# A change to a kernel

A Trainium2 kernel in raw Bass. Each change is traced through the code before it is run; then its result is given, and at the end why.

## The inputs

The reference program's inputs, by name, type and shape:

~~~text
L0_attn_x: float32 [2, 2048, 512]
L0_attn_q_w: float32 [512, 512]
L0_attn_k_w: float32 [32, 512]
L0_attn_v_w: float32 [32, 512]
L0_attn_o_w: float32 [512, 512]
L0_ffn_router_logits: float32 [512, 8]
L0_ffn_gating_einsum: float32 [8, 2, 512, 512]
L0_ffn_linear: float32 [8, 512, 512]
L0_ffn_per_expert_scale: float32 [8]
L0_ffn_router_scale: float32 [512]
L1_attn_W_in: float32 [512, 1536]
L1_attn_b_in: float32 [1536]
L1_attn_W_out: float32 [512, 512]
L1_attn_b_out: float32 [512]
L1_attn_gamma: float32 [512]
L1_attn_beta: float32 [512]
L1_ffn_gate_w: float32 [1408, 512]
L1_ffn_up_w: float32 [1408, 512]
L1_ffn_down_w: float32 [512, 1408]
L1_ffn_gate_s: float32 [1408]
L1_ffn_up_s: float32 [1408]
L1_ffn_down_s: float32 [512]
~~~

## The kernel

This version passes the check below. Parts that the changes do not touch are left out, as marked.

~~~python
from contextlib import ExitStack
import concourse.bass as bass
from concourse import mybir
F32 = mybir.dt.float32
F32R = mybir.dt.float32r
I32 = mybir.dt.int32
U32 = mybir.dt.uint32
ALU = mybir.AluOpType
ACT = mybir.ActivationFunctionType
AX = mybir.AxisListType
P = 128
B, S, D = 2, 2048, 512
T = B * S
NT = T // P
DC = D // P
E, H = 8, 512
# ... lines 17 to 20 left out
HEADS, HD = 16, 32
INTER = 1408
IC = INTER // P
# ... lines 24 to 28 left out
class Memory:
# ... lines 30 to 33 left out
    def sb(self, name, shape, dt=F32):
        return self.ctx.enter_context(self.nc.sbuf_tensor(f"{self.stage}_{name}", shape, dt))
    def ps(self, name, shape, dt=F32):
        return self.ctx.enter_context(self.nc.psum_tensor(f"{self.stage}_{name}_ps", shape, dt))
    def sem(self, name):
        handle = self.nc.alloc_semaphore(f"{self.stage}_{name}_sem")
        self.sems_held.append(handle)
# ... lines 41 to 45 left out
    def sems(self, name, n):
        return [self.sem(f"{name}{k}") for k in range(n)]
# ... lines 48 to 64 left out
def setup_stage(nc, const):
    with ExitStack() as ctx:
        mem = Memory(nc, ctx, "setup")
# ... lines 68 to 70 left out
        def _(pool):
            pool.memset(const["ident"][:], 0.0).then_inc(filled, 1)
            pool.memset(const["before"][:], 1.0).then_inc(filled, 1)
            pool.memset(const["ones"][:], 1.0).then_inc(filled, 1)
# ... lines 75 to 81 left out
def routing_stage(nc, stage, const, x, scale, logits_w, expert_scale, w_experts, box, yn, plan):
    with ExitStack() as ctx:
        mem = Memory(nc, ctx, stage)
# ... lines 85 to 106 left out
        both = lgT[:, (4 + 2 * TOPK) * W:(5 + 2 * TOPK) * W, :].rearrange("p w (e t) -> p (w e) t", t=NT)
# ... lines 108 to 131 left out
        x_in, y_st, raw_in = mem.sems("x_in", NX), mem.sems("y_st", NX), mem.sems("raw_in", WPIECES)
        whi_rdy, neg_rdy, wlo_in, next_in = mem.sem("whi_rdy"), mem.sem("neg_rdy"), mem.sems("wlo_in", 2), mem.sem("next_in")
# ... lines 134 to 141 left out
        def piece(buf, n):
            return buf[:, n * WPIECE:(n + 1) * WPIECE]
        @block.sync
        def _(sp):
# ... lines 146 to 159 left out
            for n in range(2 * WPIECES):
                arrived = raw_in[n] if n < WPIECES else next_in
                sp.dma_start(piece(box["lo"], n).bitcast(F32), w_experts[n // WPIECES, :, n % WPIECES, :]).then_inc(arrived, 16)
# ... lines 163 to 166 left out
        def _(pool):
# ... lines 168 to 193 left out
            for n in range(WPIECES):
                pool.wait_ge(neg_rdy, n + 1)
                pool.dma_start(piece(box["lo"], n).bitcast(F32), box["raw"][:, n % 2, :], accum_op=ALU.add).then_inc(wlo_in[n % 2], 16)
# ... lines 197 to 199 left out
        def _(act):
# ... lines 201 to 203 left out
            def step(t, k, i, last):
# ... lines 205 to 207 left out
                act.activation(yT[:, k % 2, :], tr[:, k % 2, :], ACT.Copy).then_inc(yT_rdy, 1)
                if not (isinstance(t, int) and t == 0):
                    keep(t - 1, (k - 1) % 2)
            def keep(t, k):
                act.wait_ge(lgT_rdy, t + 1)
                act.activation(lgT[0:E, bass.ds(t, 1), :], lgT_ps[k].unsqueeze(1), ACT.Copy).then_inc(lgT_kept, 1)
# ... lines 214 to 220 left out
            for n in range(WPIECES):
                act.wait_ge(raw_in[n], 16)
                act.activation(piece(box["hi"], n), piece(box["lo"], n).bitcast(F32), ACT.Copy).then_inc(whi_rdy, 1)
# ... lines 224 to 226 left out
                act.activation(box["raw"][:, n % 2, :], piece(box["hi"], n).bitcast(F32), ACT.Copy, scale=-1.0).then_inc(neg_rdy, 1)
        @block.tensor
        def _(pe):
# ... lines 230 to 262 left out
            for h, es in enumerate(halves):
                pe.matmul(count_ps[:, es], totals[:, h, :], inside[:], start=True, stop=True, skip_group_check=True)
                ins = pe.matmul(pre_ps[:, es, :], totals[:, h, :], within[:], start=False, stop=True, skip_group_check=True)
            ins.then_inc(ranked, 1)
            pe.wait_ge(tab_rdy, 4)
            for c in range(5):
                ins = pe.matmul(tab_ps[:, c, :], tabf[0:SLOT_TILES, c:c + 1], const["ident"][0:SLOT_TILES, 0:SLOT_TILES], start=True, stop=True, skip_group_check=True)
# ... lines 270 to 277 left out
        def _(dve):
# ... lines 279 to 298 left out
            def step(t, k, i, last):
                ahead = not (last and k == NX - 1)
# ... lines 301 to 305 left out
                dve.reciprocal(rstd[:, bass.ds(t, 1)], sd[:, bass.ds(t, 1)]).then_inc(rstd_rdy, 1)
# ... lines 307 to 320 left out
            then(dve.reciprocal(small["rr"][:], small["msd"][:]))
# ... lines 322 to 326 left out
            def best(values, top, at, onehot):
# ... lines 328 to 330 left out
                then(dve.tensor_reduce(at[:], wide["cand"][:], AX.X, ALU.min))
                then(dve.tensor_tensor(onehot[:], spread(at[:], E), spread(iota_e[:], NT, 1), ALU.is_equal))
# ... lines 333 to 355 left out
            dve.tensor_copy(plan["slot"][:].rearrange("p k t -> p (k t)"), slotf[:])
# ... lines 357 to 384 left out
            for row, column in enumerate((2, 3, 1, 4)):
# ... lines 386 to 388 left out
            then(dve.reciprocal(share[:, 0, :], small["den"][:]))
# ... lines 390 to 393 left out
def expert_stage(nc, stage, const, yn, ys, w_experts, box, plan):
    with ExitStack() as ctx:
        mem = Memory(nc, ctx, stage)
        w_hi, w_lo, raw = box["hi"], box["lo"], box["raw"]
        AHEAD = 4
# ... lines 399 to 409 left out
        at = mem.ps("at", [P, 2, H])
        dn = mem.ps("dn", [P, 2, D])
        raw_in, w_rdy, hi_w = mem.sems("raw_in", 2), mem.sem("w_rdy"), mem.sem("hi_w")
        rows_rdy, x_in, st, hi_next = mem.sem("rows_rdy"), mem.sems("x_in", AHEAD), mem.sems("st", 2), mem.sem("hi_next")
# ... lines 414 to 420 left out
        def _(pool):
# ... lines 422 to 431 left out
            def load(e, n):
                pool.dma_start(raw[:, n % 2, :], w_experts[bass.ds(e, 1), :, n, :].rearrange("a p m -> (a p) m")).then_inc(raw_in[n % 2], 16)
            def refill(j, e):
                with pool.If(e > 0):
                    off = pool.value_load(plan["next"][0:1, 2, bass.ds(j, 1)], min_val=0, max_val=WPIECES * WPIECE)
                    after = pool.value_load(plan["next"][0:1, 1, bass.ds(j, 1)], min_val=0, max_val=E - 1)
                    read = pool.value_load(plan["next"][0:1, 3, bass.ds(j, 1)], min_val=0, max_val=E - 3)
                    pool.wait_ge(dn_rdy, j + 3 - LAG)
                    for n in range(WPIECES):
                        pool.wait_ge(raw_in[n % 2], read * (16 * WPIECES // 2) + 16 * (n // 2 + 1))
                        part = bass.ds(off + n * WPIECE, WPIECE)
                        pool.tensor_tensor(w_hi[:, part], raw[:, n % 2, :], const["ones"][:, 0:1].to_broadcast([P, WPIECE]), ALU.mult).then_inc(hi_w, 1)
                        pool.wait_ge(hi_w, read * WPIECES + (n + 1))
                        pool.tensor_tensor(w_lo[:, part], raw[:, n % 2, :], w_hi[:, part].bitcast(F32), ALU.subtract).then_inc(w_rdy, 1)
# ... lines 446 to 448 left out
                        else:
                            load(after, n + 2 - WPIECES)
# ... lines 451 to 455 left out
            for n in range(WPIECES):
                part = slice((WPIECES + n) * WPIECE, (WPIECES + n + 1) * WPIECE)
                raw_part = w_lo[:, part].bitcast(F32)
                pool.tensor_tensor(w_hi[:, part], raw_part, const["ones"][:, 0:1].to_broadcast([P, WPIECE]), ALU.mult).then_inc(hi_next, 1)
# ... lines 460 to 471 left out
        def _(sp):
            sp.sem_inc(st[0], 16)
            sp.sem_inc(st[1], 16)
            def step(j, k, i, last):
# ... lines 476 to 481 left out
        def _(pe):
            warm(pe, const, tr[:, 0, 0:P], 10)
            used = pe.value_load(plan["used"][0:1, 0:1], min_val=FULL, max_val=NTL)
            def where_used(j, matmuls, done):
                if isinstance(j, int) and j >= FULL:
                    with pe.If(used > j):
                        matmuls()
                    with pe.Else():
                        pe.sem_inc(done, 1)
# ... lines 491 to 499 left out
            def up(j, k):
# ... lines 501 to 505 left out
                def matmuls():
                    for c in range(DC):
                        xh, xl = x_hi[:, k, c * P:(c + 1) * P], x_lo[:, k, c * P:(c + 1) * P]
                        for n, (a, w) in enumerate(((xh, w_hi), (xh, w_lo), (xl, w_hi))):
# ... lines 510 to 514 left out
            def turn_act(j, k):
                pe.wait_ge(ac_rdy, j + 2)
                pe.wait_ge(alo_rdy, j + 1)
                for c in range(DC):
                    ins = pe.transpose(at[:, k, c * P:(c + 1) * P], ac[:, k, c * P:(c + 1) * P], const["ident"][:])
                ins.then_inc(at_rdy, 1)
            def down(j, k):
                off = pe.value_load(plan["tile"][0:1, 1, bass.ds(j, 1)], min_val=0, max_val=WPIECES * WPIECE)
                pe.wait_ge(alo_rdy, j + 3)
                def matmuls():
                    for c in range(DC):
                        ah, al = a_hi[:, k, c * P:(c + 1) * P], a_lo[:, k, c * P:(c + 1) * P]
                        for n, (a, w) in enumerate(((ah, w_hi), (ah, w_lo), (al, w_hi))):
# ... lines 528 to 556 left out
        def _(act):
            def x_part(j, k):
                act.wait_ge(tr_rdy, j + 1)
                act.activation(x_hi[:, k, :], tr[:, k, :], ACT.Copy).then_inc(xhi_rdy, 1)
# ... lines 561 to 563 left out
            def a_part(j, k):
                act.wait_ge(at_rdy, j + 1)
                act.activation(a_hi[:, k, :], at[:, k, :], ACT.Copy).then_inc(ahi_rdy, 1)
            def out(j, k, i):
                act.wait_ge(dn_rdy, j + 3)
                act.wait_ge(st[k], 16 * (i + 1))
                act.activation(ob[:, k, :], dn[:, k, :], ACT.Copy).then_inc(ob_rdy, 1)
# ... lines 571 to 587 left out
        def _(dve):
# ... lines 589 to 594 left out
            def a_part(j, k):
                dve.wait_ge(ahi_rdy, j + 1)
                dve.tensor_tensor(a_lo[:, k, :], at[:, k, :], a_hi[:, k, :].bitcast(F32), ALU.subtract).then_inc(alo_rdy, 1)
# ... lines 598 to 610 left out
class Front:
    def __init__(self, mem, const, x, nx, ny, joined=None, x_new=None, ng=2):
        self.const, self.x, self.nx, self.ny, self.joined, self.x_to, self.ng = const, x, nx, ny, joined, x_new, ng
# ... lines 614 to 620 left out
        self.x_in = mem.sems("x_in", nx)
        (self.bn_rdy, self.mv_rdy, self.sd_rdy, self.rstd_rdy, self.y_rdy, self.tr_rdy, self.hi_rdy, self.lo_rdy) = (
            mem.sem(n) for n in ("bn_rdy", "mv_rdy", "sd_rdy", "rstd_rdy", "y_rdy", "tr_rdy", "hi_rdy", "lo_rdy"))
        if joined:
            self.gb = mem.sb("gb", [P, ng, TOPK, D])
            self.g_in = mem.sems("g_in", ng)
            self.x_st = mem.sems("x_st", nx)
# ... lines 628 to 643 left out
    def gather(self, pool, begin=0, end=NT):
        ys, plan = self.joined
        for t in range(begin, end):
            if t >= self.ng:
                pool.wait_ge(self.x_rdy, t - self.ng + 1)
            for k in range(TOPK):
                pool.indirect_dma_start(
                    self.gb[:, t % self.ng, k, :], None, ys, bass.IndirectOffsetOnAxis(ap=plan["slot"][:, k, t:t + 1], axis=0),
# ... lines 652 to 666 left out
    def first(self, dve):
# ... lines 668 to 670 left out
    def normalise(self, dve, t, k, i, ky, ahead):
# ... lines 672 to 678 left out
        dve.reciprocal(self.rstd[:, k % 2:k % 2 + 1], self.sd[:, k % 2:k % 2 + 1]).then_inc(self.rstd_rdy, 1)
# ... lines 680 to 695 left out
    def hi(self, act, t, k, to):
        act.wait_ge(self.tr_rdy, t + 1)
        act.activation(to, self.tr[:, k % 2, :].rearrange("p (c m) -> p c m", c=DC), ACT.Copy).then_inc(self.hi_rdy, 1)
    def lo(self, dve, t, k, to, hi):
        dve.wait_ge(self.hi_rdy, t + 1)
        dve.tensor_tensor(to, self.tr[:, k % 2, :].rearrange("p (c m) -> p c m", c=DC), hi.bitcast(F32), ALU.subtract).then_inc(self.lo_rdy, 1)
# ... lines 702 to 706 left out
def projection_stage(nc, stage, const, x, x_new, joined, q_w, k_w, v_w, q_parts, kst, v, spare):
    with ExitStack() as ctx:
        mem = Memory(nc, ctx, stage)
        ys, plan = joined
        NQ = HEADS * HD
        NG, QC = NT // GA, NQ // P
        NX, NGB, NY, NQB = 8, 6, 2, 4
        AHEAD = GA
# ... lines 715 to 723 left out
        wkv_hi, wkv_lo = mem.sb("wkv_hi", [P, DC, 4 * HD], F32R), mem.sb("wkv_lo", [P, DC, 4 * HD], F32R)
        q_hi, q_lo = mem.sb("q_hi", [P, NQB, QW], F32R), mem.sb("q_lo", [P, NQB, QW], F32R)
        vT = mem.sb("vT", [HD, QW])
# ... lines 727 to 729 left out
        v_ps = mem.ps("v", [P, GA, HD])
# ... lines 731 to 734 left out
        w_in, x_in, g_in, x_st, q_st = (mem.sems(n, k) for n, k in (("w_in", DC), ("x_in", NX), ("g_in", NGB), ("x_st", NX), ("q_st", NQB)))
# ... lines 736 to 739 left out
        def _(sp):
# ... lines 741 to 749 left out
            def query(s):
                g, m, k = s // QC, s % QC, s % NQB
                sp.wait_ge(sm["qlo_rdy"], s + 1)
                for n, part in enumerate((q_hi, q_lo)):
# ... lines 754 to 756 left out
            for n in range(3):
                sp.dma_start(raw_kv[:, :, n * HD:(n + 1) * HD], k_w).then_inc(sm["kv_in"], 16)
            sp.dma_start(raw_kv[:, :, 3 * HD:], v_w).then_inc(sm["kv_in"], 16)
# ... lines 760 to 781 left out
        def _(pool):
            def gather(t):
                if t >= NGB:
                    pool.wait_ge(sm["x_rdy"], t - NGB + 1)
                for k in range(TOPK):
                    pool.indirect_dma_start(
                        gb[:, t % NGB, k, :], None, ys, bass.IndirectOffsetOnAxis(ap=plan["slot"][:, k, t:t + 1], axis=0),
# ... lines 789 to 796 left out
        def _(pe):
# ... lines 798 to 804 left out
            def keys_values(g):
# ... lines 806 to 812 left out
                for c in range(DC):
                    for n, (a, b) in enumerate(products((wkv_hi[:, c, :], wkv_lo[:, c, :]), (y_hi[:, g2, c, :], y_lo[:, g2, c, :]))):
                        ins = pe.matmul(kv_ps[:], a, b, start=(c == 0 and n == 0), stop=(c == DC - 1 and n == 2))
                ins.then_inc(sm["kv_rdy"], 1)
            def query(s):
# ... lines 818 to 820 left out
                for c in range(DC):
# ... lines 822 to 824 left out
                    for n, (a, b) in enumerate(products(wq, (y_hi[:, g2, c, :], y_lo[:, g2, c, :]))):
                        ins = pe.matmul(q_ps[:, s % 2, :], a, b, start=(c == 0 and n == 0), stop=(c == DC - 1 and n == 2))
                ins.then_inc(sm["q_rdy"], 1)
            def values(g):
# ... lines 829 to 831 left out
                for j in range(GA):
                    ins = pe.transpose(v_ps[:, j, :], vT[:, j * P:(j + 1) * P], const["ident"][0:HD, 0:HD])
# ... lines 834 to 846 left out
        def _(act):
# ... lines 848 to 857 left out
            def high(t):
# ... lines 859 to 861 left out
                act.activation(tile_of(y_hi, t), tr[:, t % 2, :].rearrange("p (c m) -> p c m", c=DC), ACT.Copy).then_inc(sm["hi_rdy"], 1)
            def weights_kv():
                act.wait_ge(sm["kv_in"], 64)
                act.activation(wkv_hi[:], raw_kv, ACT.Copy).then_inc(sm["kvhi_rdy"], 1)
            def weights_q(c):
                act.wait_ge(w_in[c], 16)
                act.activation(wq_hi[:, c, :], raw_q[:, c, :], ACT.Copy).then_inc(sm["qwhi_rdy"], 1)
            def keys_values(g):
                act.wait_ge(sm["kv_rdy"], g + 1)
                act.activation(kst[0:3 * HD, g * QW:(g + 1) * QW], kv_ps[0:3 * HD, :], ACT.Copy).then_inc(sm["khi_rdy"], 1)
                if g:
                    act.wait_ge(sm["v_rdy"], g)
                act.activation(vT[:], kv_ps[3 * HD:, :], ACT.Copy).then_inc(sm["vT_rdy"], 1)
            def values(g):
                act.wait_ge(sm["v_rdy"], g + 1)
                act.activation(v[:, g * GA:(g + 1) * GA, :], v_ps[:], ACT.Copy).then_inc(sm["v_kept"], 1)
            def query(s):
# ... lines 879 to 882 left out
                act.activation(q_hi[:, k, :], q_ps[:, s % 2, :], ACT.Copy).then_inc(sm["qhi_rdy"], 1)
# ... lines 884 to 919 left out
        def _(dve):
# ... lines 921 to 932 left out
            def scales(t):
# ... lines 934 to 937 left out
                dve.reciprocal(rs[:, k:k + 1], sd[:, k:k + 1]).then_inc(sm["rs_rdy"], 1)
# ... lines 939 to 949 left out
            def keys(g):
                dve.wait_ge(sm["khi_rdy"], g + 1)
                kl = kst[HD:2 * HD, g * QW:(g + 1) * QW]
                dve.tensor_tensor(kl, kv_ps[HD:2 * HD, :], kl.bitcast(F32), ALU.subtract).then_inc(sm["klo_rdy"], 1)
# ... lines 954 to 983 left out
                if s + AHEAD + 3 < NT:
                    front(s + AHEAD + 3)
                if s + AHEAD + 2 < NT:
                    scales(s + AHEAD + 2)
                if s + AHEAD < NT:
                    low(s + AHEAD)
                if s % QC == 1:
                    keys(s // QC)
                if s:
                    query(s - 1)
            query(NT - 1)
QT = S // P
HALF = HEADS // 2
UNITS = 2 * QT
BATCH = 4
SBANKS, MBANKS = 3, 4
LEAD = 24
# ... lines 1001 to 1009 stand in the diff
def attention_stage(nc, stage, const, q_parts, kst, v, attn, o_w, w_hi, w_lo):
    with ExitStack() as ctx:
# ... lines 1012 to 1031 stand in the diff
                                 "p_rdy", "pv_rdy", "pair_rdy", "sum_rdy", "inv_rdy", "o_rdy",
                                 "vals_kept", "sums_kept"))
        block = ctx.enter_context(nc.Block())
        N = B * QT
        HALVES = 2 * N
        BATCHES = N * UNITS // BATCH
# ... lines 1038 to 1044 stand in the diff
            return half if at == 0 and i == 3 and 0 <= half < HALVES else None
        am_use = []
        for c in range(-LEAD // BATCH, BATCHES):
            for i in range(2 * BATCH):
                if 2 * (c * BATCH + LEAD) + i < PIECES_ALL:
                    am_use.append(("max", 2 * (c * BATCH + LEAD) + i))
# ... lines 1051 to 1066 stand in the diff
                n, h = divmod(x, 2)
                k = n % 2
                for r, part in enumerate((0, 0, 1)):
                    src = q_parts[part, h * HALF * HD:(h + 1) * HALF * HD, n * P:(n + 1) * P].rearrange("(h d) q -> d h q", d=HD)
                    sp.dma_start(qst[r * HD:(r + 1) * HD, k, h * HALF:(h + 1) * HALF, :].bitcast(F32), src).then_inc(q_in[k][h], 16)
            def maxima(x):
                n, h = divmod(x, 2)
                sp.wait_ge(mT_kept, x + 1)
                for part in range(2):
                    row = KROWS + part
                    sp.dma_start(qst[row:row + 1, n % 2, h * HALF:(h + 1) * HALF, :].bitcast(F32),
                                 mT[part * HALF:(part + 1) * HALF, :]).then_inc(m_in[h], 16)
            for x in range(4):
                load(x)
            for c in range(DC):
                sp.dma_start(raw[:, c, :], o_w[:, c, :]).then_inc(w_in, 16)
            maxima(0)
            for x in range(HALVES):
                if x + 1 < HALVES:
                    maxima(x + 1)
                if x + 4 < HALVES:
# ... lines 1088 to 1090 left out
        def _(pe):
# ... lines 1092 to 1098 left out
            def score(s):
                half, r = divmod(s, HPIECES)
                n, h = divmod(half, 2)
                kt, g = divmod(r, 2)
# ... lines 1103 to 1105 left out
                hh = h * HALF + g * 4
                o = (n // QT) * S + kt * P
                pe.matmul(sc[:, s % SBANKS, :], kst[0:KROWS + 2, o:o + P], qst[0:KROWS + 2, n % 2, hh:hh + 4, :],
                          start=True, stop=True).then_inc(s_rdy, 1)
            def maxi(a):
                half, r = divmod(a, HPIECES)
                n, h = divmod(half, 2)
                hd, block = divmod(r, KBLOCKS)
                if r == 0:
                    pe.wait_ge(q_in[n % 2][h], (n // 2) * 48 + 48)
                bank = am_bank(("max", a))
                o = (n // QT) * S + block * 4 * P
                pe.matmul(am[:, bank, :], qst[0:KROWS, n % 2, h * HALF + hd, :], kst[0:KROWS, o:o + 4 * P],
                          start=True, stop=True).then_inc(am_rdy, 1)
            def turn(half):
                pe.wait_ge(ms_rdy, half + 1)
                bank = am_bank(("turn", half))
                pe.transpose(am[0:2 * HALF, bank, 0:P], msplit[:].rearrange("p s h -> p (s h)").bitcast(F32),
                             const["ident"][:]).then_inc(mT_rdy, 1)
            def values(u):
                half, kt = divmod(u, QT)
                n = half // 2
                pe.wait_ge(p_rdy, SBANKS + 2 * u + 2)
                for j in range(4):
# ... lines 1130 to 1146 stand in the diff
                        score(s)
                for i in range(2 * BATCH):
                    a, s = 2 * (c * BATCH + LEAD) + i, 2 * c * BATCH + SBANKS + i
                    if a < PIECES_ALL:
                        maxi(a)
                    if turn_due(c, i) is not None:
                        turn(turn_due(c, i))
                    if c >= 0 and s < PIECES_ALL:
                        score(s)
# ... lines 1156 to 1172 stand in the diff
            act.sem_inc(pair_rdy, RING // 2)
            act.wait_ge(w_in, 16 * DC)
# ... lines 1175 to 1190 stand in the diff
                if g == 0:
                    act.wait_ge(pv_rdy, u + 1)
                    if u % 2 == 0:
                        act.wait_ge(pair_rdy, u // 2 + 1)
                act.activation(pt[:, u % RING, g * 4 * P:(g + 1) * 4 * P], sc[:, s % SBANKS, :], ACT.Exp, scale=HD ** -0.5).then_inc(p_rdy, 1)
                c, i = divmod(s + 1 - AHEAD, 2 * BATCH)
# ... lines 1197 to 1220 stand in the diff
            def maxi(a):
                half, r = divmod(a, HPIECES)
                hd, block = divmod(r, KBLOCKS)
                hh = (half % 2) * HALF + hd
                dve.wait_ge(am_rdy, a + 1)
                dve.tensor_reduce(mx[:, hh, block:block + 1], am[:, am_slot["max", a] % MBANKS, :], AX.X, ALU.max).then_inc(mx_rdy, 1)
            def split(half):
                h = half % 2
                dve.wait_ge(mx_rdy, HPIECES * (half + 1))
                dve.tensor_reduce(neg[:], mx[:, h * HALF:(h + 1) * HALF, :], AX.X, ALU.max, negate=True).then_inc(neg_rdy, 1)
                dve.wait_ge(mT_rdy, half + 1)
                dve.tensor_reduce(msplit[:, 0, :], mx[:, h * HALF:(h + 1) * HALF, :], AX.X, ALU.max, negate=True).then_inc(neg_rdy, 1)
                dve.wait_ge(neg_rdy, 2 * half + 2)
                dve.tensor_tensor(msplit[:, 1, :], neg[:], msplit[:, 0, :].bitcast(F32), ALU.subtract).then_inc(ms_rdy, 1)
            def keep(half):
                n, h = divmod(half, 2)
                dve.wait_ge(mT_rdy, half + 2)
                if half:
                    dve.wait_ge(m_in[1 - h], n * 32 + (32 if h else 0))
                dve.tensor_copy(mT[:], am[0:2 * HALF, am_slot["turn", half] % MBANKS, 0:P]).then_inc(mT_kept, 1)
            def shares(half, piece):
                if piece == 0:
                    dve.wait_ge(sums_kept, half + 1)
# ... lines 1244 to 1255 stand in the diff
                    if a < PIECES_ALL:
                        maxi(a)
                    if turn_due(c, i) is not None:
                        keep(turn_due(c, i))
# ... lines 1260 to 1272 stand in the diff
    with ExitStack() as ctx:
        mem = Memory(nc, ctx, stage)
        NX = 4
        a_hi = mem.sb("a_hi", [P, 2, D], F32R)
        a_lo = mem.sb("a_lo", [P, 2, D], F32R)
        xb = mem.sb("xb", [P, NX, D])
        ob = mem.sb("ob", [P, 2, D])
        pr = mem.ps("pr", [P, 2, D])
        x_in, st = mem.sems("x_in", NX), mem.sems("st", 2)
        hi_rdy, lo_rdy, pr_rdy, ob_rdy = (mem.sem(n) for n in ("hi_rdy", "lo_rdy", "pr_rdy", "ob_rdy"))
        block = ctx.enter_context(nc.Block())
        def rows(t):
            return attn[:, bass.ds(t, 1)].rearrange("p a h m -> p a (h m)")
        @block.sync
        def _(sp):
            def load(t, k):
                sp.dma_start(xb[:, k, :], x[bass.ds(t * P, P), :]).then_inc(x_in[k], 16)
            for k in range(2):
# ... lines 1291 to 1293 left out
            def step(t, k, i, last):
                sp.wait_ge(ob_rdy, t + 3)
                sp.dma_start(x_new[bass.ds(t * P, P), :], ob[:, k % 2, :]).then_inc(st[k % 2], 16)
                if not last:
# ... lines 1298 to 1302 left out
        def _(act):
            act.sem_inc(pr_rdy, 2)
            def step(t, k, i, last):
                act.wait_ge(pr_rdy, t + 1)
                act.activation(a_hi[:, k % 2, :].unsqueeze(1), rows(t), ACT.Copy).then_inc(hi_rdy, 1)
            looped(act, NT, NX, step)
        @block.vector
        def _(dve):
# ... lines 1311 to 1314 left out
            def step(t, k, i, last):
                if not (last and k == NX - 1):
# ... lines 1317 to 1323 left out
        def _(pe):
            pe.sem_inc(ob_rdy, 2)
            def step(t, k, i, last):
                pe.wait_ge(lo_rdy, t + 1)
                pe.wait_ge(ob_rdy, t + 1)
                for c in range(DC):
                    cut = slice(c * P, (c + 1) * P)
                    for n, (a, b) in enumerate(products((a_hi[:, k % 2, cut], a_lo[:, k % 2, cut]), (w_hi[:, c, :], w_lo[:, c, :]))):
# ... lines 1332 to 1336 left out
def ffn_stage(nc, stage, const, x, x_new, joined, w_gate, w_up, w_down, gate_s, up_s, down_s, x_out):
    with ExitStack() as ctx:
        mem = Memory(nc, ctx, stage)
        f = Front(mem, const, x, 2 * GF, GF, joined, x_new)
        with nc.sbuf_tensor(f"{stage}_raw", [P, 3, IC, D], F32) as raw:
            raw_g, raw_u, raw_d = raw[:, 0], raw[:, 1], raw[:, 2]
# ... lines 1343 to 1347 left out
        HALVES = -(-IC // 2)
        rb, ob = mem.sb("rb", [P, GF, D]), mem.sb("ob", [P, GF, D])
        gs, us, ds_ = mem.sb("gs", [P, IC]), mem.sb("us", [P, IC]), mem.sb("ds", [P, D])
        diff, total, flag = mem.sb("diff", [P, 3 * HALVES]), mem.sb("total", [P, 1]), mem.sb("flag", [1, 1], I32)
        gu = mem.ps("gu", [P, 2, 2, FW])
        dn = mem.ps("dn", [P, GF, D])
        gu_in, d_in = mem.sems("gu_in", IC), mem.sems("d_in", IC)
# ... lines 1355 to 1357 left out
        r_in, st = mem.sems("r_in", GF), mem.sems("st", GF)
        gu_rdy, sg_rdy, h_rdy, hhi_rdy, hlo_rdy, dn_rdy, o_half, o_rdy = (
            mem.sem(n) for n in ("gu_rdy", "sg_rdy", "h_rdy", "hhi_rdy", "hlo_rdy", "dn_rdy", "o_half", "o_rdy"))
# ... lines 1361 to 1363 left out
        AHEAD = 3
# ... lines 1365 to 1370 left out
        def downs(m):
            per = -(-IC // (AHEAD + 1))
            first = (m + AHEAD - IC) * per
            return range(first, min(first + per, IC)) if m + AHEAD >= IC else range(0)
# ... lines 1375 to 1379 left out
        def _(sp):
            for t in range(GF):
                f.load(sp, t, t)
            for m in range(IC):
                for to, w in ((raw_g, w_gate), (raw_u, w_up)):
                    sp.dma_start(to[:, m, :], w[:, m, :]).then_inc(gu_in[m], 16)
                if m == 0:
                    for to, src in ((gs, gate_s), (us, up_s)):
                        sp.dma_start(to[:], src).then_inc(s_in, 16)
# ... lines 1389 to 1401 left out
            for g in range(NG):
                for j in range(GF):
                    sp.wait_ge(o_rdy, g * GF + (j + 1))
# ... lines 1405 to 1409 left out
                for j in range(GF):
                    sp.wait_ge(o_rdy, g * GF + (j + 3))
# ... lines 1412 to 1434 left out
        def _(pe):
            f.free(pe)
            pe.sem_inc(h_rdy, 2)
            pe.sem_inc(o_rdy, 2)
# ... lines 1439 to 1444 left out
            def up(g, g2, m, low):
                k = (g2 * IC + m) % 2
                pe.wait_ge(h_rdy, g * IC + (m + 1))
                for q, (hi, lo) in enumerate(((wg_hi, wg_lo), (wu_hi, wu_lo))):
                    for c in range(DC):
                        ab = passes((y_hi[:, g2, c, :], y_lo[:, g2, c, :]), (hi[:, m, c * P:(c + 1) * P], lo[:, m, c * P:(c + 1) * P]), low)
                        for n, (y, w) in enumerate(ab):
                            ins = pe.matmul(gu[:, k, q, :], w, y, start=(c == 0 and n == 0), stop=(c == DC - 1 and n == len(ab) - 1))
                ins.then_inc(gu_rdy, 1)
            def compare():
                pe.wait_ge(diff_rdy, 2)
                pe.wait_ge(h_rdy, IC + 1)
                pe.matmul(gu[0:1, 1, 0, 0:1], const["ones"][:, 0:1], total[:], start=True, stop=True).then_inc(diff_rdy, 1)
            def down(g, j, low, first=False):
                pe.wait_ge(o_rdy, g * GF + (j + 1))
                for m in range(IC):
                    if j == 0:
                        pe.wait_ge(hlo_rdy, g * IC + (m + 3))
                    if first and j == 0:
                        pe.wait_ge(wlo_rdy, DOWN + m + 1)
                    if first and j == 1 and m == COMPARE_AT:
# ... lines 1466 to 1468 left out
                    for n, (a, b) in enumerate(ab):
# ... lines 1470 to 1499 left out
        def _(act):
# ... lines 1501 to 1503 left out
            def high(m):
                act.wait_ge(gu_in[m], 32)
                act.activation(wu_hi[:, m, :], raw_u[:, m, :], ACT.Copy).then_inc(whi_u, 1)
# ... lines 1507 to 1520 left out
            def part(g, m):
                act.wait_ge(h_rdy, g * IC + (m + 3))
                act.activation(h_hi[:, m, :], hf[:, (g * IC + m) % 2, :], ACT.Copy).then_inc(hhi_rdy, 1)
# ... lines 1524 to 1550 left out
            for q in range(HALVES):
                if q == HALVES - 2:
# ... lines 1553 to 1570 left out
        def _(dve):
# ... lines 1572 to 1592 left out
            def output(g, j):
# ... lines 1594 to 1599 left out
                dve.tensor_tensor(ob[:, j, :], ob[:, j, :], rb[:, j, :], ALU.add).then_inc(o_rdy, 1)
            f.first(dve)
# ... lines 1602 to 1643 left out
            dve.wait_ge(cmp_rdy, 3 * HALVES)
# ... lines 1645 to 1666 left out
def keyvalue_stage(nc, stage, const, x, w_kv, w_qT, w_out, b_kv, b_q, b_out, gamma, beta, beta_row, angles, x_out):
    with ExitStack() as ctx:
        mem = Memory(nc, ctx, stage)
        NB = QT
# ... lines 1671 to 1680 left out
        raw = mem.sb("raw", [P, 2 * DC, D])
# ... lines 1682 to 1685 left out
        aw, weighed, qb_w = raw[:, 0:DC, :], raw[:, DC:2 * DC, :], raw[:, DC, :].rearrange("p (c f) -> p c f", f=P)
# ... lines 1687 to 1697 left out
        asum, half, afac = mem.sb("asum", [P, DC]), mem.sb("half", [P, 1]), mem.sb("afac", [P, DC])
# ... lines 1699 to 1702 left out
        names = ("small_in", "bkv_in", "wo_in", "bo_in", "eps_rdy", "bet_rdy", "bk_rdy", "bk_kept", "whi_rdy", "wlo_rdy",
# ... lines 1704 to 1706 left out
                 "b_kept", "xy_rdy", "ohi_rdy", "olo_rdy", "o_rdy", "o_half", "ob_rdy")
        sm = {n: mem.sem(n) for n in names}
        w_in, x_in, xs_in, cs_in, o_st = (mem.sems(n, k) for n, k in (("w_in", DC), ("x_in", 2), ("xs_in", NX), ("cs_in", 2), ("o_st", 2)))
# ... lines 1710 to 1714 left out
        def _(sp):
# ... lines 1716 to 1721 left out
            for to, src in ((gam, gamma), (bet, beta), (bq, b_q)):
                sp.dma_start(to[:], src).then_inc(sm["small_in"], 16)
# ... lines 1724 to 1729 left out
            for t in range(NT):
# ... lines 1731 to 1733 left out
                if t == 0:
                    for to, src in ((bet_row, beta_row.partition_broadcast(P)), (wq[:], w_qT), (wo[:], w_out)):
                        sp.dma_start(to, src).then_inc(sm["wo_in"], 16)
# ... lines 1737 to 1760 left out
        def _(pe):
# ... lines 1762 to 1770 left out
            def keysvalues(t):
# ... lines 1772 to 1778 left out
                for c in range(DC):
# ... lines 1780 to 1783 left out
                    for h in range(2):
                        w = (wk_hi[:, c, h * D:(h + 1) * D], wk_lo[:, c, h * D:(h + 1) * D])
                        for n, (a, bb) in enumerate(products((t_hi[:, k, c * P:(c + 1) * P], t_lo[:, k, c * P:(c + 1) * P]), w)):
                            ins = pe.matmul(kv_ps[:, k, h, :], a, bb, start=(c == 0 and n == 0), stop=(c == DC - 1 and n == 2))
                ins.then_inc(sm["kv_rdy"], 1)
            def bias(c):
                pe.wait_ge(sm["bet_rdy"], DC)
                pe.wait_ge(w_in[c], 16)
                for h in range(2):
                    ins = pe.matmul(kv_ps[:, 1, h, :], bet_w[:, c, :], raw[:, c * 2 + h, :], start=(c == 0), stop=(c == DC - 1))
                if c == DC - 1:
                    ins.then_inc(sm["bk_rdy"], 1)
            def sums(b):
                pe.wait_ge(sm["acc_rdy"], (b + 1) * NB)
                if b:
                    pe.wait_ge(sm["a_kept"], b)
                for c in range(DC):
                    ins = pe.matmul(a_ps[:, c:c + 1], acc[:, b, c * P:(c + 1) * P], const["ones"][:, 0:1], start=True, stop=True)
                ins.then_inc(sm["a_rdy"], 1)
# ... lines 1803 to 1818 left out
            def out(t):
# ... lines 1820 to 1829 left out
                for c in range(DC):
                    for n, (a, bb) in enumerate(products((t_hi[:, k, c * P:(c + 1) * P], t_lo[:, k, c * P:(c + 1) * P]), (m_hi[b][:, c, :], m_lo[b][:, c, :]))):
                        ins = pe.matmul(kv_ps[:, o // 2, o % 2, :], a, bb, start=(c == 0 and n == 0), stop=(c == DC - 1 and n == 2))
                ins.then_inc(sm["o_rdy"], 1)
# ... lines 1834 to 1837 left out
            for t in range(NT):
                if t + 2 < NT:
                    turn(t + 2)
                if t == SUMS_AT + 1:
                    sums(0)
# ... lines 1843 to 1848 left out
            for t in range(NT):
                out(t)
                if t == 0:
                    sums(1)
# ... lines 1853 to 1857 left out
        def _(pool):
            for c in range(DC):
                pool.dma_start(raw[:, 2 * c:2 * c + 2, :], w_kv[:, 2 * c:2 * c + 2, :]).then_inc(w_in[c], 16)
# ... lines 1861 to 1881 left out
        def _(act):
# ... lines 1883 to 1895 left out
            def high(t):
# ... lines 1897 to 1900 left out
                act.activation(t_hi[:, k, :], tr[:, k, :], ACT.Copy).then_inc(sm["thi_rdy"], 1)
            def keep(t):
                act.activation(yT[:, t, :], tr[:, t % 2, :], ACT.Copy).then_inc(sm["yT_rdy"], 1)
            def weight(c):
                act.wait_ge(w_in[c], 16)
                act.activation(wk_hi[:, c, :], raw[:, 2 * c:2 * c + 2, :].rearrange("p h d -> p (h d)"), ACT.Copy, scale=gam[:, c:c + 1]).then_inc(sm["whi_rdy"], 1)
# ... lines 1907 to 1915 left out
            def mixed(b, m):
                act.wait_ge(sm["m_rdy"], b * DC + m + 1)
                act.activation(m_hi[b][:, m, :], m_ps[:], ACT.Copy, scale=gam[:, m:m + 1]).then_inc(sm["mhi_rdy"], 1)
            def high_again(t):
                if t < 2:
                    act.wait_ge(sm["kv_rdy"], NT - 1 + t)
                else:
                    act.wait_ge(sm["o_rdy"], t - 1)
                act.activation(t_hi[:, t % 2, :], yT[:, t, :], ACT.Copy).then_inc(sm["ohi_rdy"], 1)
# ... lines 1925 to 1954 left out
            def whole(t):
# ... lines 1956 to 1958 left out
            whole(0)
            for t in range(NT):
                if t + 2 < NT:
                    high_again(t + 2)
                if t + 1 < NT:
                    whole(t + 1)
# ... lines 1965 to 1967 left out
        def _(dve):
# ... lines 1969 to 1977 left out
            def scales(t):
# ... lines 1979 to 1982 left out
                dve.reciprocal(rs[:, k, :], sd[:, k, :]).then_inc(sm["rs_rdy"], 1)
# ... lines 1984 to 1990 left out
            def weight(c):
                dve.wait_ge(sm["whi_rdy"], c + 1)
                dve.scalar_tensor_tensor(wk_lo[:, c, :], raw[:, 2 * c:2 * c + 2, :].rearrange("p h d -> p (h d)"), gam[:, c:c + 1], wk_hi[:, c, :].bitcast(F32),
# ... lines 1994 to 2009 left out
            def gather(t):
                k, b = t % 2, t // NB
                dve.wait_ge(sm["nrm_rdy"], t + 1)
                dve.reciprocal(rn[:], nrm[:, k, :]).then_inc(sm["rn_rdy"], 1)
# ... lines 2014 to 2037 left out
            def query_bias(t):
# ... lines 2039 to 2048 left out
                elif t == 4 + 2 * DC:
# ... lines 2050 to 2052 left out
                    for c in range(DC):
                        dve.tensor_scalar(qb_w[:, c, :], const["ones"][:], qb[:, c:c + 1], None, ALU.mult).then_inc(sm["qbw_rdy"], 1)
# ... lines 2055 to 2067 left out
            for c in range(DC):
                dve.tensor_scalar(bet_w[:, c, :], const["ones"][:], bet[:, c:c + 1], None, ALU.mult).then_inc(sm["bet_rdy"], 1)
# ... lines 2070 to 2106 left out
            for t in range(NT):
                b, k, o = t // NB, t % 2, t % 4
                dve.wait_ge(sm["o_rdy"], t + 1)
# ... lines 2110 to 2126 left out
def build(nc, a, out):
# ... lines 2128 to 2132 left out
    with ExitStack() as ctx:
        mem = Memory(nc, ctx, "all")
        const = {"ident": mem.sb("ident", [P, P]), "before": mem.sb("before", [P, P]), "ones": mem.sb("ones", [P, P]), "eps": mem.sb("eps", [P, 1])}
        plan = {"slot": mem.sb("slot", [P, TOPK, NT], U32), "weight": mem.sb("weight", [P, TOPK, NT])}
# ... lines 2137 to 2141 left out
                       "raw": held.sb("raw", [P, 2, WPIECE])}
# ... lines 2143 to 2149 left out
        with ExitStack() as attended:
            outputs = Memory(nc, attended, "attended")
            attn = outputs.sb("attn", [P, NT, 2, 2 * P])
# ... lines 2153 to 2201 left out
~~~

## The check

Each version is built for the chip and then run in the instruction-level simulator with its race detector on. The run must end, and the outputs must be finite and agree with the reference within bounds. A version can fail by a data race, a semaphore race, a deadlock, NaN or inf, wrong values, a read of memory that it has not written, or a refusal by the build. The simulator fills memory that was never written with NaN and refuses most reads of bytes that still belong to an earlier tile.

## Change 1, to the kernel above

~~~diff
--- before.py
+++ after.py
@@ -1001,9 +1001,8 @@
 RING = 8
 PAIRS = UNITS // 2
 HPAIRS = PAIRS // 2
-QUADS = (1, 3, 5)
-LAG_QUAD = 3
-LAG_SUM = 2
+SETS = 3
+FOLD_AFTER = (4, 7, 10, 13)
 KBLOCKS = S // (4 * P)
 PIECES = 4
 KROWS = 3 * HD
@@ -1012,20 +1011,21 @@
         mem = Memory(nc, ctx, stage)
         qst = mem.sb("qst", [P, 2, HEADS, P], F32R)
         pt = mem.sb("pt", [P, RING, HALF * P])
-        pairs = mem.sb("pairs", [P, HPAIRS, HALF * P])
+        pairs = mem.sb("pairs", [P, SETS * 2 + HPAIRS - 2, HALF * P])
         mx = mem.sb("mx", [P, HEADS, KBLOCKS])
         neg = mem.sb("neg", [P, HALF])
         msplit = mem.sb("msplit", [P, 2, HALF], F32R)
         mT = mem.sb("mT", [2 * HALF, P])
         inv = mem.sb("inv", [P, 2 * P])
-        raw = mem.sb("raw", [P, DC, D])
-        kept = mem.sb("kept", [P, 2, 2, 2 * P])
+        vals = mem.sb("vals", [P, SETS, 2 * P])
+        whole = mem.sb("whole", [P, 2, 2 * P])
+        raw = attn[:, NT - DC:NT, :, :].rearrange("p c h q -> p c (h q)")
         sc = mem.ps("sc", [P, SBANKS, 4 * P])
         am = mem.ps("am", [P, MBANKS, 4 * P])
         pv = mem.ps("pv", [P, 2, 2 * P])
         q_in = [mem.sems(f"q_in{k}_", 2) for k in range(2)]
         m_in = mem.sems("m_in", 2)
-        quad_in = mem.sems("quad_in", len(QUADS))
+        fold_in = mem.sems("fold_in", len(FOLD_AFTER))
         w_in, whi_rdy = mem.sem("w_in"), mem.sem("whi_rdy")
         am_rdy, mx_rdy, neg_rdy, ms_rdy, mT_rdy, mT_kept, s_rdy, p_rdy, pv_rdy, pair_rdy, sum_rdy, inv_rdy, o_rdy, vals_kept, sums_kept = (
             mem.sem(n) for n in ("am_rdy", "mx_rdy", "neg_rdy", "ms_rdy", "mT_rdy", "mT_kept", "s_rdy",
@@ -1038,7 +1038,6 @@
         PIECES_ALL = 2 * N * UNITS
         HPIECES = 2 * QT
         PER_HALF = QT // BATCH
-        SUMS = len(QUADS) + HPAIRS - 1 - QUADS[-1]
         AHEAD = 2 * BATCH + SBANKS
         def turn_due(c, i):
             half, at = divmod(c + 2, PER_HALF)
@@ -1051,16 +1050,8 @@
                 if turn_due(c, i) is not None:
                     am_use.append(("turn", turn_due(c, i)))
         am_slot = {use: k for k, use in enumerate(am_use)}
-        def batch_sums(c):
-            due = []
-            for p in range(c * BATCH // 2, (c + 1) * BATCH // 2):
-                for lag in (LAG_QUAD, LAG_SUM):
-                    half, j = divmod(p - lag, HPAIRS)
-                    if 0 <= half < HALVES and (j in QUADS if lag == LAG_QUAD else j > QUADS[-1]):
-                        due.append((half, j))
-            return due
-        def sums_until(half, j):
-            return half * SUMS + (QUADS.index(j | 1) + 1 if j <= QUADS[-1] else len(QUADS) + j - QUADS[-1])
+        def slot(half, j):
+            return 2 * (half % SETS) + j if j < 2 else 2 * SETS + j - 2
         @block.sync
         def _(sp):
             def load(x):
@@ -1130,17 +1121,15 @@
                     ins = pe.matmul(pv[HD * j:HD * (j + 1), 0, :], v[:, (n // QT) * QT + kt, :], pt[:, u % RING, 2 * P * j:2 * P * (j + 1)],
                                     start=(kt == 0), stop=(kt == QT - 1), skip_group_check=True)
                 ins.then_inc(pv_rdy, 1)
-            def sums(half, j):
-                if j in QUADS:
-                    pe.wait_ge(quad_in[QUADS.index(j)], 16 * (half + 1))
-                    slot = j - 1
-                else:
-                    pe.wait_ge(pair_rdy, RING // 2 + half * HPAIRS + j + 1)
-                    slot = j
+            def add_up(half, j, first, last):
                 for i in range(4):
-                    ins = pe.matmul(pv[HD * i:HD * (i + 1), 1, :], const["ones"][:, 0:HD], pairs[:, slot, 2 * P * i:2 * P * (i + 1)],
-                                    start=False, stop=(j == HPAIRS - 1), skip_group_check=True)
-                ins.then_inc(sum_rdy, 1)
+                    ins = pe.matmul(pv[HD * i:HD * (i + 1), 1, :], const["ones"][:, 0:HD], pairs[:, slot(half, j), 2 * P * i:2 * P * (i + 1)],
+                                    start=first, stop=last, skip_group_check=True)
+                if last:
+                    ins.then_inc(sum_rdy, 1)
+            def sums(half):
+                pe.wait_ge(fold_in[-1], 16 * (half + 1))
+                add_up(half, 0, False, True)
             for c in range(-LEAD // BATCH, BATCHES):
                 if c == 0:
                     for s in range(SBANKS):
@@ -1156,17 +1145,20 @@
                 if c < 0:
                     continue
                 half, at = divmod(c, PER_HALF)
-                if at == 0 and half:
+                if at == 0 and half >= 1:
                     pe.wait_ge(vals_kept, half)
-                if at == 1 and half:
-                    pe.wait_ge(sums_kept, half)
-                for done, j in batch_sums(c):
-                    sums(done, j)
+                if at == 1 and half >= 2:
+                    pe.wait_ge(sums_kept, half - 1)
+                if at == 0 and half >= 2:
+                    sums(half - 2)
                 for u in range(c * BATCH, (c + 1) * BATCH):
                     values(u)
+            sums(HALVES - 2)
             pe.wait_ge(vals_kept, HALVES)
-            for done, j in batch_sums(BATCHES):
-                sums(done, j)
+            pe.wait_ge(sums_kept, HALVES - 1)
+            for j in range(HPAIRS):
+                pe.wait_ge(pair_rdy, RING // 2 + (HALVES - 1) * HPAIRS + j + 1)
+                add_up(HALVES - 1, j, j == 0, j == HPAIRS - 1)
         @block.scalar
         def _(act):
             act.sem_inc(pv_rdy, RING)
@@ -1175,16 +1167,16 @@
             for c in range(DC):
                 act.activation(w_hi[:, c, :], raw[:, c, :], ACT.Copy).then_inc(whi_rdy, 1)
             def keep_values(half):
-                if half >= 2:
-                    act.wait_ge(o_rdy, half - 1)
+                if half >= SETS:
+                    act.wait_ge(o_rdy, half - SETS + 1)
                 act.wait_ge(pv_rdy, RING + QT * (half + 1))
-                act.activation(kept[:, half % 2, 0, :], pv[:, 0, :], ACT.Copy).then_inc(vals_kept, 1)
+                act.activation(vals[:, half % SETS, :], pv[:, 0, :], ACT.Copy).then_inc(vals_kept, 1)
             def keep_sums(half):
                 if half >= 2:
                     act.wait_ge(inv_rdy, PIECES * (half - 1))
-                act.wait_ge(sum_rdy, SUMS * (half + 1))
-                act.wait_ge(pv_rdy, RING + min(QT * (half + 1) + BATCH, N * UNITS))
-                act.activation(kept[:, half % 2, 1, :], pv[:, 1, :], ACT.Copy).then_inc(sums_kept, 1)
+                act.wait_ge(sum_rdy, half + 1)
+                act.wait_ge(pv_rdy, RING + min(QT * (half + 2) + BATCH, N * UNITS))
+                act.activation(whole[:, half % 2, :], pv[:, 1, :], ACT.Copy).then_inc(sums_kept, 1)
             for s in range(PIECES_ALL):
                 u, g = divmod(s, 2)
                 act.wait_ge(s_rdy, s + 1)
@@ -1197,24 +1189,39 @@
                 half, at = divmod(c, PER_HALF)
                 if i == 0 and at == PER_HALF - 1 and half >= 0:
                     keep_values(half)
-                if i == 0 and at == 0 and half > 0:
-                    keep_sums(half - 1)
+                if i == 0 and at == 0 and half >= 2:
+                    keep_sums(half - 2)
             keep_values(HALVES - 1)
+            keep_sums(HALVES - 2)
             keep_sums(HALVES - 1)
         @block.gpsimd
         def _(pool):
             for c in range(DC):
                 pool.wait_ge(whi_rdy, c + 1)
                 pool.tensor_tensor(w_lo[:, c, :], raw[:, c, :], w_hi[:, c, :].bitcast(F32), ALU.subtract)
+            def fold(half, k):
+                if not 0 <= half < HALVES - 1:
+                    return
+                to = slot(half, 0)
+                if k:
+                    pool.wait_ge(fold_in[k - 1], 16 * (half + 1))
+                if k < len(FOLD_AFTER) - 1:
+                    pool.wait_ge(pair_rdy, RING // 2 + half * HPAIRS + 2 * k + 4)
+                    put, get = pairs[:, to:to + 2, :], pairs[:, slot(half, 2 * k + 2):slot(half, 2 * k + 2) + 2, :]
+                else:
+                    put, get = pairs[:, to, :], pairs[:, to + 1, :]
+                pool.dma_start(put, get, accum_op=ALU.add).then_inc(fold_in[k], 16)
             for p in range(N * PAIRS):
                 half, j = divmod(p, HPAIRS)
-                if half:
-                    pool.wait_ge(sum_rdy, sums_until(half - 1, j))
+                if j == 0 and half >= SETS:
+                    pool.wait_ge(sum_rdy, half - SETS + 1)
+                if j >= 2 and j % 2 == 0 and half:
+                    pool.wait_ge(fold_in[j // 2 - 1], 16 * half)
                 pool.wait_ge(p_rdy, SBANKS + 4 * p + 4)
-                pool.tensor_tensor(pairs[:, j, :], pt[:, 2 * p % RING, :], pt[:, (2 * p + 1) % RING, :], ALU.add).then_inc(pair_rdy, 1)
-                if j in QUADS:
-                    pool.wait_ge(pair_rdy, RING // 2 + p + 1)
-                    pool.dma_start(pairs[:, j - 1, :], pairs[:, j, :], accum_op=ALU.add).then_inc(quad_in[QUADS.index(j)], 16)
+                pool.tensor_tensor(pairs[:, slot(half, j), :], pt[:, 2 * p % RING, :], pt[:, (2 * p + 1) % RING, :], ALU.add).then_inc(pair_rdy, 1)
+                for k, after in enumerate(FOLD_AFTER):
+                    if j == after % HPAIRS:
+                        fold(half - after // HPAIRS, k)
         @block.vector
         def _(dve):
             dve.sem_inc(mT_rdy, 1)
@@ -1244,12 +1251,12 @@
                     if half:
                         dve.wait_ge(o_rdy, half)
                 cut = slice(2 * P // PIECES * piece, 2 * P // PIECES * (piece + 1))
-                dve.reciprocal(inv[:, cut], kept[:, half % 2, 1, cut]).then_inc(inv_rdy, 1)
+                dve.reciprocal(inv[:, cut], whole[:, half % 2, cut]).then_inc(inv_rdy, 1)
             def output(half):
                 n, h = divmod(half, 2)
                 dve.wait_ge(inv_rdy, PIECES * (half + 1))
                 dve.wait_ge(vals_kept, half + 1)
-                dve.tensor_tensor(attn[:, n, h, :], kept[:, h, 0, :], inv[:], ALU.mult).then_inc(o_rdy, 1)
+                dve.tensor_tensor(attn[:, n, h, :], vals[:, half % SETS, :], inv[:], ALU.mult).then_inc(o_rdy, 1)
             for c in range(-LEAD // BATCH, BATCHES):
                 for i in range(2 * BATCH):
                     a = 2 * (c * BATCH + LEAD) + i
@@ -1260,13 +1267,13 @@
                 half, at = divmod(c + 3, PER_HALF)
                 if at == 0 and 0 <= half < HALVES:
                     split(half)
-                half, at = divmod(c - PER_HALF - 1, PER_HALF)
+                half, at = divmod(c - 2 * PER_HALF - 1, PER_HALF)
                 if half >= 0:
                     shares(half, at)
                     if at == PIECES - 1:
                         output(half)
-            for half in range((BATCHES - PER_HALF - 1) // PER_HALF, HALVES):
-                for piece in range(max(0, BATCHES - PER_HALF * (half + 1) - 1), PIECES):
+            for half in range((BATCHES - 2 * PER_HALF - 1) // PER_HALF, HALVES):
+                for piece in range(max(0, BATCHES - PER_HALF * (half + 2) - 1), PIECES):
                     shares(half, piece)
                 output(half)
 def output_stage(nc, stage, const, attn, w_hi, w_lo, x, x_new):
~~~

### Trace

1. The hunks, in order.
   - Constants: QUADS and the LAGs give way to SETS=3 and FOLD_AFTER=(4,7,10,13).
   - SBUF: `pairs` grows from 8 to 12 slots. `kept` splits into `vals` (3) and `whole` (2). `raw` becomes a view of the last 4 rows of `attn`. `fold_in` (4 semaphores) replaces `quad_in`.
   - `batch_sums` and `sums_until` go; `slot` comes.
   - PE: one folded sum per half, two halves late. In the tail, `sums(HALVES - 2)` comes first, then the waits, then eight unfolded sums.
   - ACT: `keep_values` and `keep_sums` get new lags and buffers.
   - Pool: `fold` DMAs and new reuse waits.
   - DVE: shares and outputs move 4 batches later.

2. Numbers: N=32, HALVES=64, HPAIRS=8, PER_HALF=4, BATCHES=256, PIECES_ALL=2048, AHEAD=11.

3. Space. The stage's own tensors: qst 16384, pt 32768, pairs 49152, mx 256, neg 32, msplit 64, mT 512, inv 1024, vals 3072, whole 2048, in all 105312 bytes. attn adds 65536, w_hi and w_lo 16384, constants about 1568 with eps padded, and slot and weight 512 if TOPK is 2. With kst taken as 16384 and v as 4096 (declarations left out) the sum is 209792. The Trainium skill gives about 208 KiB usable, 212992 bytes. About 3200 bytes remain, and hidden tensors cannot be counted. Nothing printed shows an overflow.

4. Does the `raw` alias collide with `attn`? The view is rows 28..31, 512 floats each, matching D. It is loaded by SP and read by ACT after `w_in`. Pool reads it after `whi_rdy`. DVE first writes row 28 at half 56. Pool's reads precede all its pair adds; each core works through its share in order, so a later add's completion implies those reads ended. The chain pair_rdy, exp, p_rdy, values, `vals_kept` reaches DVE long before half 56. That orders the reuse.

5. Pair slots. Half h puts j=0,1 in slots 2*(h%3)+j and j=2..7 in slots 6..11. Half 0 uses 0,1; half 1 uses 2,3; half 2 uses 4,5; half 3 uses 0,1 again behind `sum_rdy` >= 1, which is sums(0). Half 63 waits for 61, which is sums(60), the last user of that set.

6. Folds of half 0:
   - k=0 after j=4 waits pair_rdy >= 4+4 and adds slots 6,7 to 0,1.
   - k=1 after j=7 waits 4+6 and adds 8,9.
   - k=2 after half 1's j=2 waits 4+8 and adds 10,11.
   - k=3 after half 1's j=5 adds slot 1 to 0.

   Each k above 0 waits `fold_in[k - 1]`, so no two accumulates on one destination are in flight. Half 1's j=2, 4, 6 wait `fold_in[0]`, `[1]`, `[2]` >= 16 before overwriting 6, 8, 10. The odd j follow on the same queue. `fold(62,2)` is issued at half 63 j=2, ahead of the j=6 wait, so that wait can be met.

7. Can two DMAs share one `fold_in` increment? For k=0,1,2 the reuse waits separate consecutive halves. For k=3, pool never waits `fold_in[3]`. `fold(h+1,3)` is issued at half h+2, j=5, after `p_rdy` covers unit 16(h+2)+11. Exp of that unit needs values of the unit 8 earlier, 16(h+2)+3. PE runs those after `pe.wait_ge(fold_in[-1], 16 * (h + 1))`. The earlier DMA has therefore landed.

8. Accumulation bits. pv is 2*256*4 = 2048 bytes per partition: values and sums share one bank. By the Trainium skill's PSUM page a start clears the bits of the whole bank in the quadrant, not the data. values of half h-1 clear them at kt=0; sums(h-2), with start=False, then finds clear bits and overwrites. Values of h clear bits again but leave the sum. Half 2 gives sums(0) this way, half 63 gives sums(61), and the tail gives sums(62). The last half uses start=True at j=0 after both halves of the bank were kept. Arithmetic is right.

9. Bank sharing in the body. At at==0 PE waits `vals_kept` >= half before `sums(half - 2)`. `keep_sums(half-2)` waits `pv_rdy` through batch 0 of `half`, and PE stops at at==1 on `sums_kept` >= half-1 before more values. At half 2: `sum_rdy` 1, `pv_rdy` 8+36, and PE waits `sums_kept` 1. Neither ACT read meets a PE write there.

10. Deadlock in the body? ACT reaches keep_sums(h-2) after s=32h+10, the last score PE issues before batch 4h's values, so both sides proceed. The fold needed by PE at c=4h was issued at pair 8(h-1)+5. `keep_values(h)` needs output(h-3), done by DVE around c=4h, while ACT is at c=4h+3. `keep_sums(h)` needs shares of h-2, finished at c=4h+4, before ACT's c=4h+8. No cycle appears.

11. DVE tail: c=255 gives divmod(246,4)=(61,2). The tail starts at half 61, piece max(0,256-252-1)=3, then halves 62 and 63 whole. No piece is skipped or repeated.

12. PE and ACT tails. Does `sums(HALVES - 2)` meet an ACT read? keep_values(63) would fall at c=255, i=0, hence s=2050, beyond 2047. It therefore runs after the loop, waiting only `o_rdy` >= 61 and `pv_rdy` >= 8+1024. That last value comes from PE's final values(1023). ACT then reads `pv[:, 0, :]`.

13. On PE, directly after values(1023) stands `sums(HALVES - 2)`. Its only wait is `fold_in[-1]` >= 16*63, raised by pool's DMA and unrelated to ACT's read. Its four matmuls write `pv[HD * i:HD * (i + 1), 1, :]` in all four quadrants of that same bank. `pe.wait_ge(vals_kept, HALVES)` comes only after it. The removed tail had the wait before the sums.

14. Could another edge close this? `vals_kept` was last waited at 63 at half 63's start; `sums_kept` 62 at its at==1. Neither follows keep_values(63). The fold depends on p_rdy, whose exps all precede keep_values(63) on ACT. The two accesses are unordered. The columns are disjoint, so values need not be damaged logically, but the Trainium skill says a TensorE write and a ScalarE read in one bank and quadrant collide even on disjoint columns.

15. After it, the eight final sums wait `vals_kept` 64 and `sums_kept` 63, so only sums(62) is exposed. Folding, slots, bits and lags all hold up. The missing order holds on every run, though actual overlap depends on when the last fold lands. The forecast is a PSUM bank conflict between PE's `sums(HALVES - 2)` and ACT's `keep_values(HALVES - 1)`, reported as a data race.

Verdict before the run: it fails with a data race (chance of passing: 10 in 100).

### Result

The version failed with a data race.

~~~text
PsumBankConflict: PSUM bank conflict (core 0): Activation READ(attend_pv_ps) and the earlier PE WRITE(attend_pv_ps) both use PSUM bank 7, partitions 0-31, and nothing orders them: the earlier instruction is PE instruction #12543 and engine Activation is only synchronized with PE instructions through #12542.
Prior Instruction I-22168 :  PE Matmult wait:S[attend_fold_in3_sem]>=1008 out=[dt.float32@attend_pv_ps_set+256:[[512, 32], [1, 256]]] in=[dt.float32@attend_pairs_set+4096:[[12288, 128], [1, 256]], dt.float32@all_ones_set:[[128, 128], [1, 32]]] start_tensor_calc=False stop_tensor_calc=True tile_size=(128, 32) tile_position=(0, 0) 
Current Instruction I-28289 : ACT Activation wait:S[attend_pv_rdy_sem]>=1032 out=[dt.float32@attend_vals_set:[[768, 128], [1, 256]]] in=[dt.float32@attend_pv_ps_set:[[512, 128], [1, 256]], 0, 1, 0] func=ActivationFunctionType.Copy  update:S[attend_vals_kept_sem]++1
~~~

## Trying a fix

Step 13 found this fault: the PE write is `sums(HALVES - 2)`, whose `fold_in` wait of 1008 is 16*63; the Activation read is `keep_values(HALVES - 1)`, whose `pv_rdy` wait of 1032 is 8+1024. The existing `vals_kept` wait must precede that sum.

~~~diff
--- before.py
+++ after.py
@@ -1154,6 +1154,6 @@
                 for u in range(c * BATCH, (c + 1) * BATCH):
                     values(u)
+            pe.wait_ge(vals_kept, HALVES)
             sums(HALVES - 2)
-            pe.wait_ge(vals_kept, HALVES)
             pe.wait_ge(sums_kept, HALVES - 1)
             for j in range(HPAIRS):
~~~

PE now starts the sum of half 62 only after ACT has read the values of half 63. No cycle follows: `keep_values(63)` needs `pv_rdy` 1032 and `o_rdy` 61, neither of which needs that sum, and `keep_sums(62)` comes after it on ACT. The bits stay clear, so the sum still overwrites. The remaining risk is a fault in the last `keep_sums` reads or final outputs, which the stopped run did not reach. Chance of passing: 90 in 100.

The patched version passed the check.

The run confirms the wait's new place in the simulator; the patched version was not run on a chip. The patch cures the fault: PE's tail sum now follows ACT's last read of the values. It gives up only the freedom to start that sum earlier, and keeps the folding. Another place is ACT: `keep_values(HALVES - 1)` could first wait until `sum_rdy` reaches HALVES - 1.

## Why change 1 failed

The PSUM page that step 8 names gives the rule: two engines may not touch one bank and 32-partition quadrant at the same time, even at disjoint columns. Before the change, `pe.wait_ge(vals_kept, HALVES)` stood ahead of the tail's sums.

A chip could be harmed too. If the fold has landed and `o_rdy` has reached 61 by then, the last values matmul releases both instructions. The page gives `PSUM_COLLISION`, status 1004 and mostly wrong data for colliding reads. Whether they overlap depends on when those waits are met.

The trace in hindsight. Steps 12 to 14 decided it and hold: the tail's order, the lone `fold_in[-1]` wait and the search for another edge. Step 3 rested on left-out lines for `kst`, `v` and `TOPK`; the built program settles that the space sufficed. The pass of the patched version supports the conclusions of steps 4 to 11, for the simulator only. The trace named no second fault, and the run showed none.

To carry over. When work on a PSUM bank is moved, check that waits still order it, before or after, with each other engine's accesses to the same bank and quadrant, even where the columns differ.
